# A change to a kernel

A Trainium2 kernel in raw Bass. Each change is traced through the code before it is run; then its result is given, and at the end why.

## The inputs

From the reference program:

~~~python
kernel_name = 'mk_vit_tower_postln_d1_tok_img256_r4_4946d8'
~~~

The reference program's inputs, by name, type and shape:

~~~text
x: float32 [32, 64, 64, 1]
L0_tok_p_w: float32 [3, 32]
L0_tok_p_b: float32 [32]
L0_tok_fw1: float32 [4, 32, 32, 12, 12, 2]
L0_tok_fw2: float32 [4, 32, 32, 12, 12, 2]
L0_tok_w_w: float32 [4, 32, 32]
L0_tok_w_b: float32 [4, 32]
L0_tok_bn_g: float32 [4, 32]
L0_tok_bn_b: float32 [4, 32]
L0_tok_q_w: float32 [32, 1]
L0_tok_q_b: float32 [1]
L0_attn_Wq: float32 [4, 64, 64]
L0_attn_Wk: float32 [4, 64, 64]
L0_attn_Wv: float32 [4, 64, 64]
L0_attn_Wo: float32 [4, 64, 64]
L0_attn_bo: float32 [4, 64]
L0_attn_ln1_g: float32 [4, 64]
L0_attn_ln1_b: float32 [4, 64]
L0_attn_W1: float32 [4, 64, 256]
L0_attn_b1: float32 [4, 256]
L0_attn_W2: float32 [4, 256, 64]
L0_attn_b2: float32 [4, 64]
L0_attn_ln2_g: float32 [4, 64]
L0_attn_ln2_b: float32 [4, 64]
L0_ffn_sW1: float32 [64, 64]
L0_ffn_sb1: float32 [64]
L0_ffn_sW2: float32 [64, 128]
L0_ffn_sb2: float32 [128]
L0_ffn_sW3: float32 [128, 64]
L0_ffn_sb3: float32 [64]
L0_ffn_eW1: float32 [4, 64, 128]
L0_ffn_eb1: float32 [4, 128]
L0_ffn_eW2: float32 [4, 128, 64]
L0_ffn_eb2: float32 [4, 64]
L0_ffn_eW3: float32 [4, 64, 64]
L0_ffn_eb3: float32 [4, 64]
L0_ffn_gW: float32 [64, 4]
L0_ffn_gb: float32 [4]
~~~

## The kernel

This version passes the check below. Parts that the changes do not touch are left out, as marked.

~~~python
import itertools
import numpy as np
import concourse.bass as bass
from concourse import mybir
from contextlib import ExitStack
LAYERS = 4
BATCH = 32
S = 64
CH = 32
MODES = 12
Q = 32
P = 128
# ... lines 13 to 61 left out
        for par in range(2):
# ... lines 63 to 91 left out
        both = np.einsum("jk,m->jkm", wave_x @ fx, wave_y @ fy)
# ... lines 93 to 108 left out
        pair, par = ky // 2, ky % 2
# ... lines 110 to 121 left out
        for part in range(4):
# ... lines 123 to 159 left out
def tower_kernel(nc, pixels, turned, weights, lift_rows, modes, table, grid, grid_spectra, tower_out):
# ... lines 161 to 166 left out
    KYP = MODES // 2
# ... lines 168 to 172 left out
    with ExitStack() as ctx:
        def sb(name, shape):
            return ctx.enter_context(nc.sbuf_tensor(name, shape, f32))
        def sem(name):
            return ctx.enter_context(nc.semaphore(name))
# ... lines 178 to 189 left out
        ps = ctx.enter_context(nc.psum_tensor("ps", [P, 4096], f32))
# ... lines 191 to 206 left out
        G = [A[:, 2048 * i:2048 * (i + 1)] for i in range(4)]
# ... lines 208 to 222 left out
        def bank(i, n=1):
            return ps[:, 512 * i:512 * (i + n)]
# ... lines 225 to 280 left out
        s_out = sem("s_out")
# ... lines 282 to 286 left out
        def _(sp):
# ... lines 288 to 317 left out
            sp.dma_start(kept_table, grid[:, GRID_ALL + L_TURNED:]).then_inc(s_out, 16)
            sp.wait_ge(s_out, 16)
# ... lines 320 to 322 left out
        def _(pool):
            def negate(l, ky):
                pool.wait_ge(s_rload[ky], 16 * (l + 1))
                nc.gpsimd.tensor_scalar(W[ky][:, :, 0:CH], W[ky][:, :, 0:CH], sign, 0.0, ALU.mult, ALU.add).then_inc(s_rky, 1)
# ... lines 327 to 331 left out
        def _(act):
            act.wait_ge(s_lift, 3)
            nc.scalar.copy(l_spec, bank(1)[:, 0:MODES * PAIRS]).then_inc(s_lspec, 1)
            scale, bias = small[:, 0:1], small[:, 1:2]
            for l in range(L):
                def relu(n):
                    pair = Vk[:, :, P * n:P * (n + 1)]
                    nc.scalar.activation(pair, pair, ACT.Relu, bias=bias, scale=scale).then_inc(s_relu, 1)
# ... lines 340 to 353 left out
                if l == L - 1:
# ... lines 355 to 369 left out
                    nc.scalar.activation(small[:, 10:11], small[:, 9:10], ACT.Sqrt).then_inc(s_sqrt, 1)
                    act.wait_ge(s_one, 1)
                    nc.scalar.copy(z_one[:, 0:384], bank(0)[:, 0:384]).then_inc(s_onea, 1)
                    act.wait_ge(s_oney, 1)
                    nc.scalar.copy(g_one[:, 0:512], bank(2)).then_inc(s_ga, 1)
                    act.wait_ge(s_pbias, 1)
                    act.wait_ge(s_u0, 1)
                    nc.scalar.activation(u_out[:, 0:512], bank(4), ACT.Identity, bias=small[:, 14:15], scale=1.0).then_inc(s_ua, 1)
                    break
                for q in range(OCT):
                    for r in range(4):
                        for h in range(2):
                            act.wait_ge(s_U, 2 * (UNITS * l + 4 * q + r) + h + 1)
                            nc.scalar.activation(Vm[:, 2 * h:2 * h + 2, r, 512 * q:512 * (q + 1)],
                                                 bank(half_of_u(q, r) + 2 * h, 2).rearrange("p (m n) -> p m n", m=2),
                                                 ACT.Identity, bias=w_bias[l]).then_inc(s_V, 1)
                act.wait_ge(s_bn, 3 * l + 3)
                nc.scalar.activation(small[:, 10:11], small[:, 9:10], ACT.Sqrt).then_inc(s_sqrt, 1)
        @block.vector
        def _(dve):
            chain = [0]
            def link(ins):
                chain[0] += 1
                ins.then_inc(s_chain, 1)
                dve.wait_ge(s_chain, chain[0])
            nc.vector.memset(ps[:, :], 0.0).then_inc(s_zero, 1)
# ... lines 396 to 408 left out
            def lifted(k):
# ... lines 410 to 412 left out
                for ky in range(2 * k, 2 * k + 2):
                    view = MZ[:, 512 * ky:512 * (ky + 1)].rearrange("p (i s) -> p i s", s=Q)
                    fixed = l_fixed[:, Q * ky:Q * (ky + 1)].unsqueeze(1).broadcast_to([P, PAIRS, Q])
                    nc.vector.scalar_tensor_tensor(out=view, in0=view, scalar=lift_col[:, 0:1], in1=fixed,
                                                   op0=ALU.mult, op1=ALU.add).then_inc(s_min, 1)
            for l in range(L):
# ... lines 419 to 450 left out
                if l == L - 1:
# ... lines 452 to 455 left out
                    for k in range(KYP):
# ... lines 457 to 467 left out
                        if k == 0:
# ... lines 469 to 473 left out
                            nc.vector.reduce_sum(tally[:, C_MEAN + 1:C_MEAN + 2], MZ[:, 0:32], mybir.AxisListType.X).then_inc(s_Z, 1)
# ... lines 475 to 480 left out
                    nc.vector.reduce_sum(small[:, 3:4], weighed[:, C_MEAN:C_ALL], mybir.AxisListType.X).then_inc(s_bn, 2)
# ... lines 482 to 490 left out
                    nc.vector.tensor_tensor(small[:, 15:16], small[:, 0:1], q_gain, ALU.mult).then_inc(s_p, 1)
                    dve.wait_ge(s_p, 1)
                    nc.vector.tensor_scalar(m_spectra, last_t[:, L_SPECTRA:L_SPECTRA + 48], small[:, 15:16], None,
                                            ALU.mult).then_inc(s_masks, 1)
                    dve.wait_ge(s_wp, 1)
                    link(nc.vector.tensor_copy(small[:, 17:18], bank(7)[:, 0:1]))
                    nc.vector.tensor_scalar(m_pixels, last_t[:, L_PIXELS:L_PIXELS + 256], small[:, 17:18], None,
                                            ALU.mult).then_inc(s_masks, 1)
                    link(nc.vector.tensor_tensor(small[:, 12:13], small[:, 0:1], small[:, 6:7], ALU.mult))
                    link(nc.vector.tensor_tensor(small[:, 12:13], bn_bias[l], small[:, 12:13], ALU.add))
                    nc.vector.tensor_tensor(small[:, 16:17], small[:, 12:13], q_gain, ALU.mult).then_inc(s_p, 1)
# ... lines 502 to 549 left out
                nc.vector.tensor_tensor(small[:, 4:5], small[:, 7:8], small[:, 7:8], ALU.mult).then_inc(s_bn, 1)
# ... lines 551 to 555 left out
                nc.vector.scalar_tensor_tensor(out=small[:, 1:2], in0=small[:, 0:1], scalar=small[:, 5:6], in1=bn_bias[l],
                                               op0=ALU.mult, op1=ALU.add).then_inc(s_norm, 1)
                dve.wait_ge(s_norm, l + 1)
        @block.tensor
        def _(pe):
            pe.wait_ge(s_zero, 1)
            pe.wait_ge(s_const, 96)
            nc.tensor.matmul(bank(2)[:, 0:P].rearrange("p (b c) -> p b c", b=4), lift,
                             conv_w[0].unsqueeze(1).broadcast_to([P, 4, CH]), start=True, stop=True).then_inc(s_lift, 1)
# ... lines 565 to 574 left out
            for l in range(L):
                layout = l % 2
                def forward_y(u):
# ... lines 578 to 580 left out
                    for yh in range(2):
                        for j in range(4):
                            for i in range(4):
                                rows = slice(Q * i, Q * (i + 1))
                                last = nc.tensor.matmul(bank(i)[Q * j:Q * (j + 1), :].rearrange("p (s k c) -> p s k c", s=2, k=8),
                                                        fwd_y[rows, Q * yh:Q * (yh + 1)],
                                                        T3[rows, j // 2, yh, slots, 8 * (j % 2):8 * (j % 2) + 8, :],
                                                        start=yh == 0, stop=yh == 1, tile_position=(Q * i, Q * j))
# ... lines 589 to 598 left out
                def convolve(m):
# ... lines 600 to 602 left out
                    for j in range(4):
                        for ii in range(2):
                            rows = slice(Q * (2 * (m % 2) + ii), Q * (2 * (m % 2) + ii + 1))
                            last = nc.tensor.matmul(bank(6 + ii)[Q * j:Q * (j + 1), :].rearrange("p (k n) -> p k n", k=4), conv_w[l][rows, :],
                                                    Vk[rows, 4 * j:4 * (j + 1), P * n:P * (n + 1)], start=True, stop=True,
                                                    tile_position=(rows.start, Q * j))
# ... lines 609 to 636 left out
                def grid_of(quad):
                    at = 512 * half_of_x(quad) + P * KYP
                    nc.tensor.matmul(ps[:, at:at + P], lift_w[0:64, :], grid_x[0:64, :], start=True, stop=True, tile_position=(0, 0))
                def inverse_x(quad, ks):
                    base = half_of_x(quad)
                    for k in ks:
                        for par in range(2):
                            rows = slice(64 * par, 64 * (par + 1))
                            at = 512 * (base + 2 * par) + P * k
                            last = nc.tensor.matmul(ps[:, at:at + P], MZ[rows, 1024 * k + P * quad:1024 * k + P * (quad + 1)],
                                                    inv_x[layout][rows, :], start=True, stop=True, tile_position=(64 * par, 0))
# ... lines 648 to 652 left out
                for k in range(KYP):
# ... lines 654 to 661 left out
                    for kx in range(MODES):
                        for par in range(2):
                            for kxh in range(2):
                                rows = slice(64 * kxh, 64 * (kxh + 1))
# ... lines 666 to 668 left out
                                last = nc.tensor.matmul(out.rearrange("p (i b) -> p i b", b=2),
                                                        W[ky][rows, kx, :], src, start=True, stop=True, tile_position=(64 * kxh, 64 * par))
# ... lines 671 to 673 left out
                    if l == L - 1:
# ... lines 675 to 677 left out
                        for par in range(2):
                            for kxh in range(2):
                                for ri in range(2):
                                    rows = slice(Q * (2 * kxh + ri), Q * (2 * kxh + ri + 1))
                                    at = Q * (2 * par + ri)
                                    ky = 2 * k + par
                                    src = MZ[rows, 512 * ky:512 * (ky + 1)].rearrange("p (i k b) -> p k i b", i=PAIRS, b=2)[:, 0:MODES]
                                    last = nc.tensor.matmul(bank(4 + kxh)[at:at + Q, 0:384].rearrange("p (k i b) -> p k i b", i=PAIRS, b=2),
                                                            conv_w[l][rows, :], src, start=True, stop=True, tile_position=(rows.start, at))
# ... lines 687 to 689 left out
                def unit(q, r):
                    base = half_of_u(q, r)
                    kernel, depth, back = (conv_w[l], Q, inv_y) if l else (lift_w[:, 0:CH], 1, grid_y)
                    def inverse_y(step):
                        for quad in range(2):
                            for h in range(2):
                                rows = slice(64 * h, 64 * (h + 1))
                                i = ((0, 2, 1, 3), (1, 3, 0, 2))[h][step]
                                x = Q * (16 * i + 4 * r)
                                at = 512 * (base + i) + 256 * quad + P * h
                                last = nc.tensor.matmul(ps[:, at:at + P], G[(2 * q + quad) % 4][rows, x:x + P], back[rows, :],
                                                        start=False, stop=step >= 2 and quad == 1, tile_position=(64 * h, 0))
                        return last
                    done = 2 * (UNITS * l + 4 * q + r)
                    for j in range(4):
                        for i in range(4):
                            rows = slice(Q * i, Q * i + depth)
                            nc.tensor.matmul(bank(base + i)[Q * j:Q * (j + 1), :], kernel[rows, :],
                                             Vm[rows, j, r, 512 * q:512 * (q + 1)], start=True, stop=False,
                                             tile_position=(Q * i, Q * j))
# ... lines 710 to 750 left out
            def warm(n):
                for _ in range(n):
                    nc.tensor.matmul(bank(7), first, tab[:, 0:512], start=True, stop=True)
            pe.wait_ge(s_square, 2 * PAIRS)
            warm(3)
            pe.wait_ge(s_bn, 3 * (L - 1) + 2)
            nc.tensor.matmul(bank(6)[:, 0:2], average, small[:, 2:4], start=True, stop=True).then_inc(s_join, 1)
            warm(3)
            pe.wait_ge(s_p, 1)
            nc.tensor.matmul(bank(7)[:, 0:1], last_t[0:Q, L_TURNED:], small[0:Q, 15:16], start=True, stop=True,
                             tile_position=(0, 0)).then_inc(s_wp, 1)
            pe.wait_ge(s_masks, 1)
            for k in range(KYP):
                for kxh in range(2):
                    at = Q * (k % 4)
                    last = nc.tensor.matmul(bank(kxh)[at:at + 8, 0:384], m_spectra[:, 8 * k:8 * (k + 1)],
                                            MZ[:, 1024 * k + 384 * kxh:1024 * k + 384 * (kxh + 1)],
                                            start=k < 4, stop=k >= 4 or k in (2, 3), tile_position=(0, at))
            last.then_inc(s_one, 1)
            def pixels_of(h, ks):
                for k in ks:
                    for b in range(2):
                        for kh in range(2):
                            at = 64 * b + Q * kh
                            nc.tensor.matmul(bank(4 + h)[at:at + Q, :], m_pixels[:, Q * k:Q * (k + 1)],
                                             Vk[:, 8 * kh + k, 512 * (2 * h + b):512 * (2 * h + b + 1)],
                                             start=k == 0, stop=False, tile_position=(0, at))
# ... lines 778 to 784 left out
            for h in range(2):
                for t in range(8):
                    for b in range(2):
                        for ri in range(2):
                            at = 64 * b + Q * ri
                            image = 16 * h + 8 * b + t
                            last = nc.tensor.matmul(bank(2 + h)[at:at + 2 * MODES, S * t:S * (t + 1)],
                                                    z_one[:, image:image + BATCH * (2 * MODES - 1) + 1:BATCH],
                                                    last_t[:, L_Y + S * ri:L_Y + S * (ri + 1)], start=True, stop=True, tile_position=(0, at))
# ... lines 794 to 802 left out
DEPTH = 4
EMB = 64
HEADS = 8
DH = EMB // HEADS
FF = 4 * EMB
TILES = BATCH * S // P
GROUPS = 4
GT = TILES // GROUPS
GP = GT // 2
GH = GT * HEADS
GW = GT * EMB
VW = P + 2
# ... lines 815 to 817 left out
NATURAL = 3 * P + 2 + EXPERTS
W_LN, W_B1, W_BO, W_LAYER = 896, 900, 902, 904
E_1, E_2, E_3, E_S1, E_S2, E_S3 = 0, 512, 768, 896, 1024, 1152
E_G, E_B1, E_B2, E_SB1, E_SB2, E_GB, E_B3, E_SB3, E_ALL = 1216, 1224, 1228, 1230, 1231, 1232, 1236, 1748, 1749
def token_layout(Wq, Wk, Wv, Wo, bo, ln1_g, ln1_b, W1, b1, W2, b2, ln2_g, ln2_b):
    out = np.zeros((DEPTH, P, W_LAYER), np.float32)
    for l in range(DEPTH):
        for par in range(2):
            rows = slice(EMB * par, EMB * (par + 1))
# ... lines 827 to 832 left out
            out[l, rows, W_BO] = bo[l]
            out[l, rows, W_BO + 1] = b2[l]
# ... lines 835 to 840 left out
def mixture_layout(sW1, sb1, sW2, sb2, sW3, sb3, eW1, eb1, eW2, eb2, eW3, eb3, gW, gb):
    out = np.zeros((P, E_ALL), np.float32)
    for par in range(2):
        rows = slice(EMB * par, EMB * (par + 1))
# ... lines 845 to 853 left out
            out[rows, E_B2 + ep] = eb2[2 * ep + par]
    for e in range(EXPERTS):
        out[:, E_2 + EMB * e:E_2 + EMB * (e + 1)] = eW2[e]
        out[:, E_B1 + e] = eb1[e]
        for t in range(TILES):
            at = E_B3 + EMB * (t % 8)
            out[EXPERTS * t + e, at:at + EMB] = eb3[e]
    out[:, E_S3:E_S3 + EMB] = sW3
    out[:, E_SB2] = sb2
# ... lines 863 to 869 stand in the diff
    for b, kh, i, k in itertools.product(range(2), range(2), range(4), range(8)):
        natural[b, kh, i, k, b, i, kh, k] = 1.0
    return np.concatenate([np.eye(P), own, np.eye(P) - np.kron(np.eye(2), np.full((EMB, EMB), 1.0 / EMB)), mean, prefer,
                           natural.reshape(P, P)], axis=1).astype(np.float32)
def token_kernel(nc, tower_out, layers, mixture, table, out):
    f32 = mybir.dt.float32
    ALU = mybir.AluOpType
    ACT = mybir.ActivationFunctionType
    X_AXIS = mybir.AxisListType.X
    SCALE = DH ** -0.25
    G = GROUPS
    NX = TILES * EMB
    with ExitStack() as ctx:
        def sb(name, shape):
            return ctx.enter_context(nc.sbuf_tensor(name, shape, f32))
        def sem(name):
            return ctx.enter_context(nc.semaphore(name))
        ctx.callback(shared.close)
        kept = rooms.pop()
        def in_room(i):
            return kept[:, KEPT_ALL + NX * i:KEPT_ALL + NX * (i + 1)]
        u0T = in_room(0)
        xT = in_room(1)
        sqT = in_room(2)
        h0T = in_room(3)
        hT = in_room(4)
        qs = in_room(5)
        qe = sb("qe", [P, NX])
        ks = sb("ks", [P, NX])
# ... lines 899 to 906 stand in the diff
        wsum = sb("wsum", [P, DEPTH, 4])
        bcol = sb("bcol", [P, 2 * DEPTH + 1])
        wm = sb("wm", [P, E_ALL])
        cst = sb("cst", [P, NATURAL])
        dev = sb("dev", [P, TILES])
        rdev = sb("rdev", [P, TILES])
        tiny = sb("tiny", [P, 2 + 4 * DEPTH + 3])
        st = sb("st", [P, 12, TILES])
        hst = sb("hst", [P, 4, TILES * HEADS])
        kst = sb("kst", [P, 4, TILES])
        gates = sb("gates", [P, 9, TILES * EXPERTS])
        ps = ctx.enter_context(nc.psum_tensor("tps", [P, 4096], f32))
        zT, zsq, nrm, coT, zb = qs, qe, ke, vs, ks
        ident, own, centre = (cst[:, P * i:P * (i + 1)] for i in range(3))
        mean, prefer = cst[:, 3 * P:3 * P + 2], cst[:, 3 * P + 2:3 * P + 2 + EXPERTS]
        u0, natural, first_centre = (kept[:, a:b] for a, b in ((KEPT_TOKENS, KEPT_TABLE), (KEPT_TABLE, KEPT_TABLE + P),
                                                               (KEPT_TABLE + P, KEPT_ALL)))
        def bank(g, i, at=0, n=GW):
            return ps[:, 512 * (2 * g + i) + at:512 * (2 * g + i) + at + n]
        def part(a, g, k=1):
            return a[:, k * GW * g:k * GW * (g + 1)]
        def stat(i, g):
            return st[:, i, GT * g:GT * (g + 1)]
# ... lines 930 to 937 left out
        s_bcol = sem("s_bcol")
        s_bc = sem("s_bc")
# ... lines 940 to 944 left out
        s_rb = sem("s_rb")
        s_tiny = sem("s_tiny")
        s_h0 = sem("s_h0")
        s_h = sem("s_h")
        s_kq = sem("s_kq")
        s_ks = sem("s_ks")
        s_qs = sem("s_qs")
        s_ke = sem("s_ke")
        s_qe = sem("s_qe")
# ... lines 954 to 963 stand in the diff
        s_oT = sem("s_oT")
        s_wo = sem("s_wo")
        s_x = sem("s_x")
        s_ff = sem("s_ff")
        s_gl = sem("s_gl")
        s_ff2 = sem("s_ff2")
        s_zsq = sem("s_zsq")
        s_zvar = sem("s_zvar")
        s_zdev = sem("s_zdev")
# ... lines 973 to 1002 left out
        h1 = sb("h1", [P, 18 * 512])
        h2 = sb("h2", [P, 12 * 512])
# ... lines 1005 to 1007 left out
        HALF = NX // 2
        def mbank(i, n=HALF):
            return ps[:, 512 * (i % 8):512 * (i % 8) + n]
# ... lines 1011 to 1025 left out
        def _(sp):
# ... lines 1027 to 1029 left out
            for h in range(2):
                sp.wait_ge(s_nrm, h + 1)
                for b in range(2):
                    rows, at = slice(S * b, S * (b + 1)), BATCH // 2 * h + 8 * b
                    sp.dma_start(out[at:at + 8].rearrange("t x y -> x t y"),
# ... lines 1035 to 1037 left out
        def _(pool):
            for l in range(DEPTH):
                for which in range(2):
                    pool.wait_ge(s_wl[l], 16)
                    for g in range(G):
                        pool.wait_ge(s_h0, (2 * l + which) * G + g + 1)
                        gain, bias = (wl[:, l, W_LN + 2 * which + i:W_LN + 2 * which + i + 1] for i in range(2))
                        nc.gpsimd.tensor_scalar(part(hT, g), part(h0T, g), gain, bias, ALU.mult, ALU.add).then_inc(s_h, 1)
            for g in range(G):
                pool.wait_ge(s_x, (2 * DEPTH - 2) * G + g + 1)
                nc.gpsimd.tensor_tensor(part(zb, g), part(xT, g), part(u0T, g), ALU.add).then_inc(s_zb, 1)
        @block.scalar
        def _(act):
            nc.scalar.dma_start(cst[:, :], table[:, 0:NATURAL]).then_inc(s_cst, 16)
            nc.scalar.dma_start(wl[:, 0, :], layers[0]).then_inc(s_wl[0], 16)
            for g in range(G):
                act.wait_ge(s_utr, g + 1)
                nc.scalar.copy(part(h0T, g), bank(g, 0)).then_inc(s_uraw, 1)
            act.wait_ge(s_tiny, 1)
            def deviation(n, ready, done):
                for g in range(G):
                    act.wait_ge(ready, n * G + g + 1)
                    nc.scalar.activation(dev[:, GT * g:GT * (g + 1)], bank(g, 0, 0, GT), ACT.Sqrt,
                                         bias=tiny[:, 0:1]).then_inc(done, 1)
            loads = [0]
            def preload(f):
                loads[0] += 1
                nc.scalar.activation(tiny[:, 1 + loads[0]:2 + loads[0]], tiny[:, 0:1], f)
            def square(l, which):
                for g in range(G):
                    n = 2 * l + which
                    if n:
                        act.wait_ge(s_x, (n - 1) * G + g + 1)
                    else:
                        act.wait_ge(s_u0T, g + 1)
                    nc.scalar.activation(part(sqT, g), part(xT if n else u0T, g), ACT.Square).then_inc(s_sq, 1)
            for l in range(DEPTH):
                preload(ACT.Sqrt)
# ... lines 1076 to 1096 stand in the diff
                for g in range(G):
                    act.wait_ge(s_ff, l * G + g + 1)
                    for c in range(2):
                        nc.scalar.activation(part(gl, g, 4)[:, 2 * GW * c:2 * GW * (c + 1)].rearrange("p (a n) -> p a n", a=2),
                                             bank(g, 0, 0, 1024).rearrange("p (a n) -> p a n", a=2)[:, :, GW * c:GW * (c + 1)],
                                             ACT.Gelu, bias=wl[:, l, W_B1 + c:W_B1 + c + 1]).then_inc(s_gl, 1)
            preload(ACT.Sqrt)
            for g in range(G):
                act.wait_ge(s_x, (2 * DEPTH - 1) * G + g + 1)
                nc.scalar.activation(part(sqT, g), part(xT, g), ACT.Square).then_inc(s_zsq, 1)
            deviation(0, s_zvar, s_zdev)
            preload(ACT.Exp)
# ... lines 1109 to 1120 left out
            nc.scalar.copy(coT[:, 0:P], mbank(MT, P)).then_inc(s_coT, 1)
# ... lines 1122 to 1126 left out
            preload(ACT.Sqrt)
# ... lines 1128 to 1130 left out
            for h in range(2):
                act.wait_ge(s_evar, h + 1)
                nc.scalar.activation(dev[:, 8 * h:8 * (h + 1)], mbank(MV + 3 * h, 8), ACT.Sqrt,
                                     bias=tiny[:, 0:1]).then_inc(s_edev, 1)
        @block.vector
        def _(dve):
            chain = [0]
            def link(ins):
                chain[0] += 1
                ins.then_inc(s_link, 1)
# ... lines 1141 to 1147 stand in the diff
            def centre_layer(l):
                dve.wait_ge(s_wl[l], 16)
                wo = wl[:, l, W_O:W_O + P].rearrange("p (a e) -> p a e", e=EMB)
                w2 = wl[:, l, W_2:W_2 + P].rearrange("p (a e) -> p a e", e=EMB)
                for i, w in enumerate((wo, w2)):
                    total = wsum[:, l, 2 * i:2 * i + 2]
                    link(nc.vector.reduce_sum(total, w, X_AXIS))
                    last = nc.vector.scalar_tensor_tensor(out=w, in0=total.unsqueeze(2).broadcast_to([P, 2, EMB]), scalar=-1.0 / EMB,
                                                          in1=w, op0=ALU.mult, op1=ALU.add)
                    last.then_inc(s_wcen, 1)
            def scaled(l, which):
                for g in range(G):
                    n = 2 * l + which
                    dve.wait_ge(s_ln, n * G + g + 1)
                    nc.vector.reciprocal(rdev[:, GT * g:GT * (g + 1)], dev[:, GT * g:GT * (g + 1)]).then_inc(s_r, 1)
                for g in range(G):
                    dve.wait_ge(s_rb, n * G + g + 1)
                    nc.vector.tensor_tensor(part(h0T, g), part(xT if n else u0T, g), bank(g, 0), ALU.mult).then_inc(s_h0, 1)
            def residual(l, which, done, b):
                for g in range(G):
# ... lines 1168 to 1171 left out
                    nc.vector.scalar_tensor_tensor(out=part(xT, g), in0=bank(g, b), scalar=bcol[:, 2 * l + which:2 * l + which + 1],
                                                   in1=part(zb if last_one else xT if l or which else u0T, g),
                                                   op0=ALU.add, op1=ALU.add).then_inc(s_x, 1)
            def centre_mixture():
                dve.wait_ge(s_wm, 16)
                third = [(wm[:, at:at + EMB * n].rearrange("p (n c) -> p n c", c=EMB), n) for at, n in ((E_3, 2), (E_S3, 1), (E_B3, 8))]
                for i, (w, n) in enumerate(third):
                    total = st[:, i, 0:n]
                    link(nc.vector.reduce_sum(total, w, X_AXIS))
                    nc.vector.scalar_tensor_tensor(out=w, in0=total.unsqueeze(2).broadcast_to([P, n, EMB]), scalar=-1.0 / EMB,
                                                   in1=w, op0=ALU.mult, op1=ALU.add).then_inc(s_scen, 1)
            for l in range(DEPTH):
# ... lines 1184 to 1191 stand in the diff
                    kmax = kst[:, 0, GT * g:GT * (g + n)].rearrange("p (g i) -> p g i", g=n)
                    hmax = hst[:, 0, GH * g:GH * (g + n)].rearrange("p (g h) -> p g h", g=n)
                    link(nc.vector.reduce_max(kmax, k4, X_AXIS))
                    nc.vector.tensor_tensor(ks[:, GW * g:GW * (g + n)].rearrange("p (g i n) -> p g i n", g=n, n=S), k4,
                                            kmax.unsqueeze(3).broadcast_to([P, n, GT, S]), ALU.subtract).then_inc(s_ks, n)
                    link(nc.vector.reduce_max(hmax, q4, X_AXIS))
                    nc.vector.tensor_tensor(qs[:, GW * g:GW * (g + n)].rearrange("p (g h d) -> p g h d", g=n, d=DH), q4,
                                            hmax.unsqueeze(3).broadcast_to([P, n, GH, DH]), ALU.subtract).then_inc(s_qs, n)
                for g in (0, 2):
# ... lines 1201 to 1227 stand in the diff
                if l + 1 < DEPTH:
                    centre_layer(l + 1)
                if l == 0:
                    centre_mixture()
                residual(l, 1, s_ff2, 0)
            for g in range(G):
                dve.wait_ge(s_zdev, g + 1)
                nc.vector.reciprocal(rdev[:, GT * g:GT * (g + 1)], dev[:, GT * g:GT * (g + 1)]).then_inc(s_zr, 1)
            for g in range(G):
                dve.wait_ge(s_zrb, g + 1)
                dve.wait_ge(s_x, (2 * DEPTH - 1) * G + g + 1)
                nc.vector.tensor_tensor(part(hT, g), part(xT, g), bank(g, 0), ALU.mult).then_inc(s_nT, 1)
# ... lines 1240 to 1244 left out
            def spread(i):
                return st[:, i, :].unsqueeze(2).broadcast_to(te)
            dve.wait_ge(s_sb3, 1)
            nc.vector.tensor_copy(bcol[:, 2 * DEPTH:2 * DEPTH + 1], mbank(5, 1)).then_inc(s_sb3, 1)
            link(nc.vector.tensor_tensor(gate(2), mbank(7, TILES * EXPERTS).rearrange("p (t e) -> p t e", e=EXPERTS),
                                         wm[:, E_GB:E_GB + EXPERTS].unsqueeze(1).broadcast_to(te), ALU.add))
            link(nc.vector.reduce_max(st[:, 9, :], gate(2), X_AXIS))
            nc.vector.tensor_tensor(gate(0), gate(2), spread(9), ALU.subtract).then_inc(s_glog, 1)
            dve.wait_ge(s_gexp, 1)
            link(nc.vector.reduce_sum(st[:, 9, :], gate(1), X_AXIS))
            link(nc.vector.reciprocal(st[:, 10, :], st[:, 9, :]))
            link(nc.vector.tensor_tensor(gate(2), gate(1), spread(10), ALU.mult))
            def pick_first(values, best, top, chosen):
                link(nc.vector.tensor_tensor(gate(4), gate(values), spread(best), ALU.is_ge))
                link(nc.vector.tensor_tensor(gate(4), gate(4), prefer.unsqueeze(1).broadcast_to(te), ALU.mult))
                link(nc.vector.reduce_max(st[:, top, :], gate(4), X_AXIS))
                link(nc.vector.tensor_tensor(gate(chosen), gate(4), spread(top), ALU.is_ge))
            link(nc.vector.reduce_max(st[:, 9, :], gate(2), X_AXIS))
            pick_first(2, 9, 11, 3)
            link(nc.vector.scalar_tensor_tensor(out=gates[:, 5, :], in0=gates[:, 3, :], scalar=-2.0, in1=gates[:, 2, :],
                                                op0=ALU.mult, op1=ALU.add))
            link(nc.vector.reduce_max(st[:, 10, :], gate(5), X_AXIS))
# ... lines 1267 to 1270 left out
            link(nc.vector.reciprocal(st[:, 10, :], st[:, 9, :]))
            link(nc.vector.tensor_tensor(gate(4), gate(6), spread(8), ALU.mult))
            link(nc.vector.tensor_tensor(gate(4), gate(4), gate(3), ALU.add))
            nc.vector.tensor_tensor(gate(7), gate(4), spread(10), ALU.mult)
            nc.vector.tensor_tensor(gate(8), gate(4), spread(10), ALU.mult).then_inc(s_coef, 1)
# ... lines 1276 to 1279 left out
            for half in range(2):
                for n in range(4):
# ... lines 1282 to 1285 left out
                    nc.vector.tensor_tensor(dst, dst, mbank(MC[4 * half + n]), ALU.mult).then_inc(s_hs, 1)
# ... lines 1287 to 1292 left out
            for h in range(2):
                dve.wait_ge(s_m3, h + 1)
                nc.vector.scalar_tensor_tensor(out=zT[:, HALF * h:HALF * (h + 1)], in0=mbank(M3 + h), scalar=bcol[:, 2 * DEPTH:2 * DEPTH + 1],
                                               in1=hT[:, HALF * h:HALF * (h + 1)], op0=ALU.add, op1=ALU.add).then_inc(s_zT, 1)
            for h in range(2):
                dve.wait_ge(s_edev, h + 1)
                link(nc.vector.reciprocal(rdev[:, 8 * h:8 * (h + 1)], dev[:, 8 * h:8 * (h + 1)]))
                dve.wait_ge(s_etr, h + 1)
                nc.vector.tensor_tensor(nrm[:, HALF * h:HALF * (h + 1)].rearrange("p (t e) -> p t e", e=EMB),
                                        mbank(MO + h).rearrange("p (t e) -> p t e", e=EMB),
                                        rdev[:, 8 * h:8 * (h + 1)].unsqueeze(2).broadcast_to([P, 8, EMB]), ALU.mult).then_inc(s_nrm, 1)
        @block.tensor
        def _(pe):
            for g in range(G):
                for t in range(GP):
                    last = nc.tensor.matmul(bank(g, 0, P * t, P), part(u0, g)[:, P * t:P * (t + 1)], natural, start=True, stop=True)
                last.then_inc(s_utr, 1)
            for g in range(G):
# ... lines 1311 to 1319 stand in the diff
                return last
            def spread_over_features(g):
                for t in range(GP):
                    for par in range(2):
                        r = rdev[:, GT * g + 2 * t + par:GT * g + 2 * t + par + 1].broadcast_to([P, EMB])
                        last = nc.tensor.matmul(bank(g, 0, P * t, P)[EMB * par:EMB * (par + 1), :], r, ident, start=True, stop=True)
                return last
            def variance(l, which):
                n = 2 * l + which
                for g in range(G):
                    pe.wait_ge(s_sq, n * G + g + 1)
                    token_variance(g).then_inc(s_var, 1)
                for g in range(G):
                    pe.wait_ge(s_r, n * G + g + 1)
                    spread_over_features(g).then_inc(s_rb, 1)
# ... lines 1335 to 1391 stand in the diff
                    pe.wait_ge(s_h, (2 * l + 1) * G + g + 1)
                    for c in range(2):
                        for par in range(2):
                            rows = slice(EMB * par, EMB * (par + 1))
                            last = nc.tensor.matmul(bank(g, par, GW * c), w[rows, W_1 + P * c:W_1 + P * (c + 1)],
                                                    part(hT, g)[rows, :], start=True, stop=True, tile_position=(EMB * par, 0))
                    last.then_inc(s_ff, 1)
                pe.wait_ge(s_wcen, 2 * l + 2)
                for g in range(G):
                    pe.wait_ge(s_gl, 2 * (l * G + g + 1))
                    for c in range(2):
                        for par in range(2):
                            last = nc.tensor.matmul(bank(g, 0)[EMB * par:EMB * (par + 1), :], w[:, W_2 + EMB * c:W_2 + EMB * (c + 1)],
                                                    part(gl, g, 4)[:, GW * (2 * c + par):GW * (2 * c + par + 1)],
# ... lines 1406 to 1414 left out
            nc.tensor.matmul(mbank(5, 1), centre, wm[:, E_SB3:E_SB3 + 1], start=True, stop=True).then_inc(s_sb3, 1)
# ... lines 1416 to 1421 left out
            def freed(at):
                was = at - 8
# ... lines 1424 to 1431 left out
            def first_layer(i):
# ... lines 1433 to 1437 left out
                if i < 16:
                    half, e, par = i // 8, (i // 2) % 4, i % 2
                    rows = slice(EMB * par, EMB * (par + 1))
                    last = nc.tensor.matmul(mbank(M1 + i), wm[rows, E_1 + HID * e:E_1 + HID * (e + 1)],
                                            hT[rows, HALF * half:HALF * (half + 1)], start=True, stop=True, tile_position=(EMB * par, 0))
# ... lines 1443 to 1457 left out
            nc.tensor.transpose(mbank(MT, P), gates[:, 7:9, :].rearrange("p a n -> p (a n)"), ident).then_inc(s_ctr, 1)
# ... lines 1459 to 1468 left out
            def shared_second(i):
                half, par = (i - 4) // 2, i % 2
                rows = slice(EMB * par, EMB * (par + 1))
                freed(M2[i])
                free_after(s_m1v, s_m1a, first_v, 17 + half)
                nc.tensor.matmul(mbank(M2[i]), wm[rows, E_S2:E_S2 + P], h1[rows, HALF * (16 + half):HALF * (17 + half)],
                                 start=True, stop=True, tile_position=(EMB * par, 0)).then_inc(s_m2, 1)
            def tile_of(half, par, n):
                return 8 * half + 2 * n + par
            def spread_gates(half):
                for ep in range(2):
                    for par in range(2):
                        freed(MC[4 * half + 2 * ep + par])
                    for n in range(4):
                        for par in range(2):
                            at = EMB * par + Q * half
                            rows = slice(at, at + Q)
                            for e2 in range(2):
                                one = EMB * par + EXPERTS * tile_of(half, par, n) + 2 * ep + e2
                                last = nc.tensor.matmul(mbank(MC[4 * half + 2 * ep + par])[EMB * e2:EMB * (e2 + 1), P * n:P * (n + 1)],
                                                        ident[rows, one:one + 1].broadcast_to([Q, EMB]), coT[rows, 0:P],
                                                        start=True, stop=True, tile_position=(at, EMB * e2))
# ... lines 1491 to 1502 left out
            for half in range(2):
# ... lines 1504 to 1506 left out
                for ep in range(2):
                    for par in range(2):
                        at = HALF * (8 * half + 2 * ep + par)
                        nc.tensor.matmul(dst[par], wm[:, E_3 + EMB * ep:E_3 + EMB * (ep + 1)], h2[:, at:at + HALF], start=ep == 0, stop=False)
                for par in range(2):
                    at = HALF * (4 + 2 * half + par)
                    nc.tensor.matmul(dst[par], wm[:, E_S3:E_S3 + EMB], h2[:, at:at + HALF], start=False, stop=False)
                rows = slice(Q * half, Q * (half + 1))
                for n in range(4):
                    for par in range(2):
                        at = E_B3 + EMB * (tile_of(half, par, n) % 8)
                        last = nc.tensor.matmul(dst[par][:, P * n:P * (n + 1)], wm[rows, at:at + EMB], coT[rows, 0:P],
                                                start=False, stop=n == 3, tile_position=(Q * half, EMB * par))
                last.then_inc(s_m3, 1)
            for h in range(2):
                pe.wait_ge(s_zT, h + 1)
                for t in range(4 * h, 4 * (h + 1)):
                    last = nc.tensor.transpose(mbank(MO + h)[:, P * (t % 4):P * (t % 4 + 1)], zT[:, P * t:P * (t + 1)], ident)
# ... lines 1525 to 1559 left out
~~~

## The check

Each version is built for the chip and then run in the instruction-level simulator with its race detector on. The run must end, and the outputs must be finite and agree with the reference within bounds. A version can fail by a data race, a semaphore race, a deadlock, NaN or inf, wrong values, a read of memory that it has not written, or a refusal by the build. The simulator fills memory that was never written with NaN and refuses most reads of bytes that still belong to an earlier tile.

## Change 1, to the kernel above

~~~diff
--- before.py
+++ after.py
@@ -863,7 +863,7 @@
     out[:, E_GB:E_GB + EXPERTS] = gb
     return out
 def token_constants():
-    own = np.kron(np.eye(2 * HEADS), np.ones((DH, DH)))
+    own = np.tile(np.kron(np.eye(HEADS), np.ones((DH, DH))), (2, 2))
     mean = np.kron(np.eye(2), np.full((EMB, 1), 1.0 / EMB))
     prefer = np.tile(np.arange(EXPERTS, 0.0, -1.0), (P, 1))
     natural = np.zeros((2, 2, 4, 8, 2, 4, 2, 8))
@@ -899,8 +899,8 @@
         ke = sb("ke", [P, NX])
         kqT = sb("kqT", [P, GROUPS, 2, GW])
         vs = sb("vs", [P, TILES // 2 * VW])
-        vt = vs[:, :].rearrange("p (n e) -> p n e", e=VW)
-        cx = sb("cx", [P, 2 * NX])
+        vt = vs[:, :].rearrange("p (n a e) -> p n a e", a=2, e=EMB + 1)
+        cx = sb("cx", [P, NX])
         oT = sb("oT", [P, NX])
         gl = sb("gl", [P, 4 * NX])
         wl = sb("wl", [P, DEPTH, W_LAYER])
@@ -954,10 +954,15 @@
         s_v = sem("s_v")
         s_vs = sem("s_vs")
         s_ones = sem("s_ones")
+        s_hsum = sem("s_hsum")
         s_qn = sem("s_qn")
         s_ktr = sem("s_ktr")
         s_qtr = sem("s_qtr")
-        s_kqT = sem("s_kqT")
+        s_kT = sem("s_kT")
+        s_qT = sem("s_qT")
+        s_qTv = sem("s_qTv")
+        s_krec = sem("s_krec")
+        s_oTv = sem("s_oTv")
         s_ctx = sem("s_ctx")
         s_cx = sem("s_cx")
         s_out = sem("s_attn")
@@ -1076,21 +1081,43 @@
                 square(l, 0)
                 deviation(2 * l, s_var, s_ln)
                 preload(ACT.Exp)
-                for g in range(G):
+                def k_exponential(g):
                     act.wait_ge(s_ks, l * G + g + 1)
                     nc.scalar.activation(part(ke, g), part(ks, g), ACT.Exp, scale=SCALE).then_inc(s_ke, 1)
+                def q_exponential(g):
                     act.wait_ge(s_qs, l * G + g + 1)
                     nc.scalar.activation(part(qe, g), part(qs, g), ACT.Exp, scale=SCALE).then_inc(s_qe, 1)
+                def v_copy(g):
                     act.wait_ge(s_v, l * G + g + 1)
-                    nc.scalar.copy(vt[:, GP * g:GP * (g + 1), 0:P], bank(g, 1).rearrange("p (t e) -> p t e", e=P)).then_inc(s_vs, 1)
-                for g in range(G):
+                    nc.scalar.copy(vt[:, GP * g:GP * (g + 1), :, 0:EMB],
+                                   bank(g, 1).rearrange("p (t a e) -> p t a e", t=GP, a=2)).then_inc(s_vs, 1)
+                def k_copy(g):
                     act.wait_ge(s_ktr, l * G + g + 1)
+                    nc.scalar.copy(kqT[:, g, 0, :], bank(g, 1, GW)).then_inc(s_kT, 1)
+                for g in range(2):
+                    k_exponential(g)
+                    q_exponential(g)
+                    v_copy(g)
+                for g in range(2, G):
+                    v_copy(g)
+                for g in range(2):
+                    k_copy(g)
+                for g in range(2, G):
+                    k_exponential(g)
+                for g in range(2, G):
+                    q_exponential(g)
+                    k_copy(g)
+                preload(ACT.Sqrt)
+                for g in range(G - 1):
+                    act.wait_ge(s_krec, 2 * l + g // 2 + 1)
                     act.wait_ge(s_qtr, l * G + g + 1)
-                    nc.scalar.copy(kqT[:, g].rearrange("p a n -> p (a n)"), bank(g, 0, 0, 2 * GW)).then_inc(s_kqT, 1)
-                preload(ACT.Sqrt)
+                    for i in range(GT):
+                        last = nc.scalar.activation(kqT[:, g, 1, S * i:S * (i + 1)], bank(g, 0, GW + S * i, S), ACT.Identity,
+                                                    scale=kst[:, 2, GT * g + i:GT * g + i + 1])
+                    last.then_inc(s_qT, 1)
                 for g in range(G):
                     act.wait_ge(s_out, l * G + g + 1)
-                    nc.scalar.copy(part(oT, g), bank(g, 0)).then_inc(s_oT, 1)
+                    nc.scalar.copy(part(oT, g)[0:EMB, :], bank(g, 0)[0:EMB, :]).then_inc(s_oT, 1)
                 square(l, 1)
                 deviation(2 * l + 1, s_var, s_ln)
                 preload(ACT.Gelu)
@@ -1141,7 +1168,7 @@
                 dve.wait_ge(s_link, chain[0])
             dve.wait_ge(s_cst, 16)
             nc.vector.memset(tiny[:, 0:1], EPS).then_inc(s_tiny, 1)
-            nc.vector.memset(vt[:, :, P:VW], 1.0).then_inc(s_ones, 1)
+            nc.vector.memset(vt[:, :, :, EMB:EMB + 1], 1.0).then_inc(s_ones, 1)
             for g in range(G):
                 dve.wait_ge(s_ucen, g + 1)
                 nc.vector.tensor_copy(part(u0T, g), bank(g, 1)).then_inc(s_u0T, 1)
@@ -1184,8 +1211,12 @@
                 scaled(l, 0)
                 if l == 0:
                     centre_layer(0)
+                dve.wait_ge(s_bcol, l + 1)
+                nc.vector.tensor_copy(bcol[:, 2 * l:2 * l + 2], bank(3, 1, GW, 2)).then_inc(s_bc, 1)
                 for g, n in ((0, 1), (1, 1), (2, 2)):
                     dve.wait_ge(s_kq, l * G + g + n)
+                    if n == 2:
+                        dve.wait_ge(s_vs, l * G + g + 1)
                     both = ps[:, 1024 * g:1024 * (g + n)].rearrange("p (g n) -> p g n", g=n)
                     k4 = both[:, :, 0:GW].rearrange("p g (i n) -> p g i n", n=S)
                     q4 = both[:, :, GW:2 * GW].rearrange("p g (h d) -> p g h d", d=DH)
@@ -1201,27 +1232,34 @@
                     dve.wait_ge(s_qe, l * G + g + 2)
                     q3 = qe[:, GW * g:GW * (g + 2)].rearrange("p (h d) -> p h d", d=DH)
                     hsum, hrec = hst[:, 1, GH * g:GH * (g + 2)], hst[:, 2, GH * g:GH * (g + 2)]
-                    link(nc.vector.reduce_sum(hsum, q3, X_AXIS))
+                    nc.vector.reduce_sum(hsum, q3, X_AXIS).then_inc(s_hsum, 1)
+                    for of in range(g, g + 2):
+                        dve.wait_ge(s_ctx, l * G + of + 1)
+                    sums = ps[:, 1024 * g:1024 * (g + 2)].rearrange("p (g b n) -> p g b n", g=2, b=2)[:, :, :, EMB:EMB + EMB + 2:EMB + 1]
+                    krec = kst[:, 2, GT * g:GT * (g + 2)].rearrange("p (g t b) -> p g b t", g=2, b=2)
+                    nc.vector.reciprocal(krec, sums).then_inc(s_krec, 1)
+                    dve.wait_ge(s_hsum, 2 * l + g // 2 + 1)
                     link(nc.vector.reciprocal(hrec, hsum))
                     nc.vector.tensor_tensor(qs[:, GW * g:GW * (g + 2)].rearrange("p (h d) -> p h d", d=DH), q3,
                                             hrec.unsqueeze(2).broadcast_to([P, 2 * GH, DH]), ALU.mult).then_inc(s_qn, 2)
-                def context(g, b, t):
-                    return bank(g, b, VW * t, P)
-                for first_g, n in ((0, 1), (1, 3)):
-                    for g in range(first_g, first_g + n):
-                        dve.wait_ge(s_ctx, l * G + g + 1)
-                    sums = ps[:, 1024 * first_g:1024 * (first_g + n)].rearrange("p (g b n) -> p g b n", g=n, b=2)[:, :, :, P:P + VW + 1:VW]
-                    krec = kst[:, 2, GT * first_g:GT * (first_g + n)].rearrange("p (g t b) -> p g b t", g=n, b=2)
-                    link(nc.vector.reciprocal(krec, sums))
-                    for g in range(first_g, first_g + n):
-                        for t in range(GP):
-                            for b in range(2):
-                                i = GT * g + 2 * t + b
-                                last = nc.vector.scalar_tensor_tensor(out=cx[:, P * i:P * (i + 1)], in0=context(g, b, t),
-                                                                      scalar=kst[:, 2, i:i + 1], in1=own, op0=ALU.mult, op1=ALU.mult)
-                        last.then_inc(s_cx, 1)
-                dve.wait_ge(s_bcol, l + 1)
-                nc.vector.tensor_copy(bcol[:, 2 * l:2 * l + 2], bank(3, 1, 0, 2)).then_inc(s_bc, 1)
+                for g in range(G):
+                    dve.wait_ge(s_ctx, l * G + g + 1)
+                    if g == 2:
+                        dve.wait_ge(s_qtr, l * G + G)
+                        dve.wait_ge(s_krec, 2 * l + 2)
+                        scale = kst[:, 2, GT * (G - 1):GT * G].unsqueeze(2).broadcast_to([P, GT, S])
+                        nc.vector.tensor_tensor(kqT[:, G - 1, 1, :].rearrange("p (i s) -> p i s", s=S),
+                                                bank(G - 1, 0, GW).rearrange("p (i s) -> p i s", s=S), scale, ALU.mult).then_inc(s_qTv, 1)
+                    if g < G - 1:
+                        dve.wait_ge(s_qT, l * (G - 1) + g + 1)
+                    context = ps[:, 1024 * g:1024 * (g + 1)].rearrange("p (b n) -> p b n", b=2)[:, :, 0:VW]
+                    nc.vector.tensor_tensor(part(cx, g).rearrange("p (t b n) -> p b t n", b=2, n=EMB),
+                                            context.rearrange("p b (t n) -> p b t n", t=GP)[:, :, :, 0:EMB],
+                                            own[:, 0:EMB].unsqueeze(1).unsqueeze(1).broadcast_to([P, 2, GP, EMB]),
+                                            ALU.mult).then_inc(s_cx, 1)
+                for g in range(G):
+                    dve.wait_ge(s_out, l * G + g + 1)
+                    nc.vector.tensor_copy(part(oT, g)[EMB:P, :], bank(g, 1)[EMB:P, :]).then_inc(s_oTv, 1)
                 dve.wait_ge(s_bc, l + 1)
                 residual(l, 0, s_wo, 1)
                 scaled(l, 1)
@@ -1311,9 +1349,9 @@
                 pe.wait_ge(s_uraw, g + 1)
                 nc.tensor.matmul(bank(g, 1), first_centre, part(h0T, g), start=True, stop=True).then_inc(s_ucen, 1)
             pe.wait_ge(s_cst, 16)
-            def warm(n):
+            def warm(n, g, i, at):
                 for _ in range(n):
-                    nc.tensor.matmul(bank(0, 1, GW), centre, cst[:, 0:GW], start=True, stop=True)
+                    nc.tensor.matmul(bank(g, i, at), centre, cst[:, 0:GW], start=True, stop=True)
             def token_variance(g):
                 for t in range(GP):
                     last = nc.tensor.matmul(bank(g, 0, 2 * t, 2), part(sqT, g)[:, P * t:P * (t + 1)], mean, start=True, stop=True)
@@ -1335,57 +1373,67 @@
             for l in range(DEPTH):
                 w = wl[:, l, :]
                 if l:
-                    warm(2)
+                    warm(2, 0, 1, GW)
                 variance(l, 0)
                 pe.wait_ge(s_wl[l], 16)
+                nc.tensor.matmul(bank(3, 1, GW, 2), centre, w[:, W_BO:W_BO + 2], start=True, stop=True).then_inc(s_bcol, 1)
                 for g in range(G):
                     pe.wait_ge(s_h, 2 * l * G + g + 1)
                     h = part(hT, g)
                     nc.tensor.matmul(bank(g, 0), w[:, W_K:W_K + P], h, start=True, stop=True)
+                    if g == G - 1:
+                        pe.wait_ge(s_bc, l + 1)
                     for i, done in enumerate((s_kq, s_v)):
                         for t in range(GP):
                             last = nc.tensor.matmul(bank(g, i, GW * (1 - i))[:, P * t:P * (t + 1)], h[:, P * t:P * (t + 1)],
                                                     w[:, W_QV + P * i:W_QV + P * (i + 1)], start=True, stop=True)
                         last.then_inc(done, 1)
-                pe.wait_ge(s_vs, l * G + 1)
-                for g in range(G):
-                    pe.wait_ge(s_ke, l * G + g + 1)
-                    pe.wait_ge(s_qs, l * G + g + 1)
-                    for t in range(GP):
-                        last = nc.tensor.transpose(bank(g, 0, P * t, P), part(ke, g)[:, P * t:P * (t + 1)], ident)
-                    last.then_inc(s_ktr, 1)
-                    if g % 2:
-                        warm(3 if g == 1 else 2)
+                pe.wait_ge(s_ones, 1)
+                for first_g in (0, 2):
+                    pe.wait_ge(s_qs, l * G + first_g + 2)
+                    for g in range(first_g, first_g + 2):
+                        pe.wait_ge(s_vs, l * G + g + 1)
+                        pe.wait_ge(s_ke, l * G + g + 1)
+                        for t in range(GP):
+                            last = nc.tensor.transpose(bank(g, 1, GW + P * t, P), part(ke, g)[:, P * t:P * (t + 1)], ident)
+                        last.then_inc(s_ktr, 1)
+                    warm(2, first_g, 0, 0)
+                    for g in range(first_g, first_g + 2):
+                        pe.wait_ge(s_kT, l * G + g + 1)
+                        for t in range(GP):
+                            for b in range(2):
+                                for par in range(2):
+                                    rows = slice(S * b, S * (b + 1))
+                                    at = P * t + EMB * par
+                                    last = nc.tensor.matmul(bank(g, b, (EMB + 1) * t, EMB + 1)[EMB * par:EMB * (par + 1), :],
+                                                            kqT[rows, g, 0, at:at + EMB], vt[rows, GP * g + t, par, :],
+                                                            start=True, stop=True, tile_position=(S * b, EMB * par))
+                        last.then_inc(s_ctx, 1)
                 for g in range(G):
                     pe.wait_ge(s_qn, l * G + g + 1)
                     for t in range(GP):
                         last = nc.tensor.transpose(bank(g, 0, GW + P * t, P), part(qs, g)[:, P * t:P * (t + 1)], ident)
                     last.then_inc(s_qtr, 1)
                     if g == 1:
-                        warm(4)
-                pe.wait_ge(s_ones, 1)
-                for g in range(G):
-                    pe.wait_ge(s_kqT, l * G + g + 1)
-                    pe.wait_ge(s_vs, l * G + g + 1)
-                    for t in range(GP):
-                        for b in range(2):
-                            rows = slice(S * b, S * (b + 1))
-                            last = nc.tensor.matmul(bank(g, b, VW * t, VW), kqT[rows, g, 0, P * t:P * (t + 1)],
-                                                    vt[rows, GP * g + t, :], start=True, stop=True,
-                                                    tile_position=(S * b, 0))
-                    last.then_inc(s_ctx, 1)
+                        pe.wait_ge(s_krec, 2 * l + 2)
+                        warm(2, 3, 1, GW)
                 for g in range(G):
                     pe.wait_ge(s_cx, l * G + g + 1)
+                    if g < G - 1:
+                        pe.wait_ge(s_qT, l * (G - 1) + g + 1)
+                    else:
+                        pe.wait_ge(s_qTv, l + 1)
                     for i in range(GT):
-                        last = nc.tensor.matmul(bank(g, 0, S * i, S), part(cx, g, 2)[:, P * i:P * (i + 1)],
-                                                kqT[:, g, 1, S * i:S * (i + 1)], start=True, stop=True)
+                        for par in range(2):
+                            rows = slice(EMB * par, EMB * (par + 1))
+                            last = nc.tensor.matmul(bank(g, par, S * i, S)[rows, :], part(cx, g)[rows, EMB * i:EMB * (i + 1)],
+                                                    kqT[rows, g, 1, S * i:S * (i + 1)], start=True, stop=True,
+                                                    tile_position=(EMB * par, EMB * par))
                     last.then_inc(s_out, 1)
-                nc.tensor.matmul(bank(3, 1, 0, 2), centre, w[:, W_BO:W_BO + 2], start=True, stop=True).then_inc(s_bcol, 1)
                 pe.wait_ge(s_wcen, 2 * l + 1)
                 for g in range(G):
                     pe.wait_ge(s_oT, l * G + g + 1)
-                    if g == G - 1:
-                        pe.wait_ge(s_bc, l + 1)
+                    pe.wait_ge(s_oTv, l * G + g + 1)
                     nc.tensor.matmul(bank(g, 1), w[:, W_O:W_O + P], part(oT, g), start=True, stop=True).then_inc(s_wo, 1)
                 variance(l, 1)
                 for g in range(G):
~~~

### Trace

1. Hunks in order.
- `own` becomes an 8-block diagonal of ones tiled (2, 2).
- `vt` is viewed as (n, a=2, e=65), and `cx` shrinks to NX columns.
- Semaphores: `s_kqT` goes; `s_hsum`, `s_kT`, `s_qT`, `s_qTv`, `s_krec` and `s_oTv` come.
- ACT splits exp, V copy and K copy. It scales q^T by `kst[:, 2]` for groups 0 to 2 and copies only the lower half of `oT`.
- DVE: memset of column 64, early `bcol` copy, an `s_vs` wait, reciprocals moved up, masked context over two banks, and the upper half of `oT`.
- PE: `warm` takes a place, the bias matmul moves to bank 7 columns 256..257, K transposes go to bank 2g+1 columns 256..511, and context and output matmuls become 64x64 tiles.

2. Shapes. GROUPS=4, GT=4, GP=2, GW=256, VW=130. `vs` has 8*130=1040 columns, which equals 8*2*65. `GP * g + t` runs 0..7. The V copy goes from [P,2,2,64] to [P,2,2,64]. Column 64 of each slot comes from the memset, PE waits `s_ones`, and the copy writes 0:64 only, so later layers keep the ones.

3. Is the context arithmetic right? `part(hT, g)` holds partitions (par, feature) and columns (i, s), with i=2t+b. V lies at partitions (b, s), columns (t, par, e). The transposed `ke` lies at (b, s), columns 128t+64par+d. The matmul uses rows 64b, `at = P * t + EMB * par` and `vt[rows, GP * g + t, par, :]`. Its output at partitions (par, d), bank 2g+b, columns 65t..65t+64 is one image's context plus its k sum. For t=1 the range is 65..129, inside VW.

4. Sums. `EMB:EMB + EMB + 2:EMB + 1` is 64:130:65, giving columns 64 and 129. The shape is [P,2,2,2] in (g, b, t), and `krec` has the same shape, with index 4g+2t+b=4g+i. All 128 partitions were written by par 0 and 1, so there is no unwritten read. Each sum is at least 1 because the maximum was subtracted.

5. Mask and output. Context is [P, b, t, 64]; `cx` is viewed as (t b n) and permuted to (b, t, n). `own[:, 0:EMB]` gives row d of each half its head's block, and both halves match. Only one tensor input is PSUM. q^T lies at (par, d), columns 64i+s, so multiplying by `kst[:, 2, GT*g+i]` per partition puts 1/sum on the contracted index d, as the formula needs. The output lands at partitions (par, e), banks 2g+par. ACT copies bank 2g rows 0..63 and DVE bank 2g+1 rows 64..127, so `oT` is whole.

6. Can two row tiles write one bank together? The Trainium skill's PSUM page warns that different row tiles may not. In context, row tile 64b writes bank 2g+b. In output, row tile 64par writes bank 2g+par. A bank therefore sees one row tile in either phase, and both par tiles of a context bank are column tiles. Every product has `start=True, stop=True`, so cleared bits harm no sum.

7. Bias place. PE writes bank 7 after `variance(l, 0)`. At l=0, DVE's copy out of bank 7 is behind `s_u0T`, which `s_sq` 4 covers. At l=1..3, gelu's reads are behind the `s_gl` waits. DVE then reads bank 7 while PE may write banks 0 to 6. Before Q and V of group 3, PE takes `s_bc` l+1; the K product before it is in bank 6. DVE reaches the copy after `scaled`, which needs only earlier PE work, so there is no cycle.

8. K phase, l=0. PE waits `s_qs` 2, `s_vs` 1, `s_ke` 1, then writes bank 1 columns 256..511; the V read of bank 1 is finished. Group 1 writes bank 3 after `s_vs` 2. `warm(2, 0, 0, 0)` writes bank 0, whose DVE reads ended with `s_qs` 2; DVE may now be in banks 4 and 6, and ACT in 5 and 7. Context g waits `s_kT` g+1, so ACT has left bank 2g+1. For first_g=2, `s_qs` 4 frees banks 4 and 6, `s_vs` 3 and 4 free 5 and 7, and DVE's first reciprocal reads banks 0..3.

9. Is there a cycle? ACT order is k0 q0 v0 k1 q1 v1 v2 v3, copies 0 and 1, k2 k3, q2 copy2, q3 copy3. V 2 and 3 need only projections. DVE's pair (2,2) needs `s_vs` 3, reached after exps 0 and 1, which its own earlier trips feed. DVE then needs `s_ctx` 2, which needs copies 0 and 1; these precede every later exp. Copy2 needs `s_ktr` 3, from `s_ke` 3. DVE's second pair needs `s_qe` 4 and `s_ctx` 4, neither needing its later work. No cycle.

10. Does PE overwrite bank 0 while DVE reads sums? The q transpose waits `s_qn` 1. That increment is on a DVE operation after the reciprocal, and the sequencing between them waits `s_hsum` and the link. The PSUM page describes the VectorE queue as strict FIFO, and the VectorE page has the next operation wait for the pipe to empty. The order holds.

11. ACT and DVE on bank 2g: ACT's q read takes `s_krec` 2l+g//2+1 and `s_qtr`. DVE's context read for g=0,1,2 takes `s_qT` 3l+g+1. For g=3, DVE reads q itself during trip g=2, behind `s_qtr` 4l+4 and `s_krec` 2l+2, while ACT is at most in bank 4. PE's `warm(2, 3, 1, GW)` hits bank 7 after `s_krec` 2l+2; DVE's bank 7 context read follows `s_qtr` 4, which PE issues after that warm, and matmuls complete in order. `s_krec` also covers DVE's same-engine read of `kst`.

12. Output matmul g: `s_cx` frees both banks' context, and `s_qT` or `s_qTv` l+1 frees the q half. The W_O product into bank 2g+1 waits `s_oTv`, and `s_oT` covers the lower half. Rewrites of `cx`, `kqT` and `kst` in layer l+1 follow `s_out` and `s_qT`. `s_hsum` counts 2 a layer, matching 2l+g//2+1. Preloads stay four a layer, so `tiny` fits.

13. Left out: the rest of the mixture, where a use of the old `warm` or of `cx` could hide, and the total semaphore count (plus five). Printed lines show no such use.

14. Weighing: no fault was found. The riskiest new access is DVE's context read of banks 2g and 2g+1 beside ACT's q read, closed by `dve.wait_ge(s_qT, l * (G - 1) + g + 1)`. The forecast is a pass.

Verdict before the run: it passes the check (chance of passing: 87 in 100).

### Result

The version passed the check. It also gave the right result on a Trainium2 chip.

## Why change 1 passed

A near version failed with a data race:

~~~text
PsumBankConflict: PSUM bank conflict (core 0): DVE READ(tps) and the earlier Activation READ(tps) both use PSUM bank 0, partitions 0-31, and nothing orders them: the earlier instruction is Activation instruction #227 and engine DVE is only synchronized with Activation instructions through #222.
Prior Instruction I-6415 : ACT Activation out=[dt.float32@kqT_set+448:[[2048, 128], [1, 64]]] in=[dt.float32@tps_set+448:[[4096, 128], [1, 64]], 0, dt.float32@kst_set+35:[[64, 128], [1, 1]], 0] func=ActivationFunctionType.Identity  update:S[s_qT]++1
[cut]
~~~

From that version to this one (the hunks that bear on the fault; 4 others are left out):

~~~diff
--- before.py
+++ after.py
@@ -1105,9 +1106,8 @@
                     k_exponential(g)
                 for g in range(2, G):
+                    q_exponential(g)
                     k_copy(g)
-                for g in range(2, G):
-                    q_exponential(g)
                 preload(ACT.Sqrt)
-                for g in range(G):
+                for g in range(G - 1):
                     act.wait_ge(s_krec, 2 * l + g // 2 + 1)
                     act.wait_ge(s_qtr, l * G + g + 1)
@@ -1244,6 +1244,13 @@
                                             hrec.unsqueeze(2).broadcast_to([P, 2 * GH, DH]), ALU.mult).then_inc(s_qn, 2)
                 for g in range(G):
-                    dve.wait_ge(s_qtr, l * G + g + 1)
                     dve.wait_ge(s_ctx, l * G + g + 1)
+                    if g == 2:
+                        dve.wait_ge(s_qtr, l * G + G)
+                        dve.wait_ge(s_krec, 2 * l + 2)
+                        scale = kst[:, 2, GT * (G - 1):GT * G].unsqueeze(2).broadcast_to([P, GT, S])
+                        nc.vector.tensor_tensor(kqT[:, G - 1, 1, :].rearrange("p (i s) -> p i s", s=S),
+                                                bank(G - 1, 0, GW).rearrange("p (i s) -> p i s", s=S), scale, ALU.mult).then_inc(s_qTv, 1)
+                    if g < G - 1:
+                        dve.wait_ge(s_qT, l * (G - 1) + g + 1)
                     context = ps[:, 1024 * g:1024 * (g + 1)].rearrange("p (b n) -> p b n", b=2)[:, :, 0:VW]
                     nc.vector.tensor_tensor(part(cx, g).rearrange("p (t b n) -> p b t n", b=2, n=EMB),
~~~

The delicate place is bank 2g. ACT reads q^T there from `bank(g, 0, GW + S * i, S)`, and DVE reads the context in columns 0..63 and 65..128 of the same bank. The PSUM page says any two engines on one bank and quadrant collide, two reads included. That rule decides the case, and the message applies it.

For groups 0 to 2 the order comes from `dve.wait_ge(s_qT, l * (G - 1) + g + 1)`, counted against one `s_qT` increment per group from ACT's `for g in range(G - 1)`. Group 3 needs no such wait: DVE scales it itself, behind `s_qtr` and `s_krec`.

The near version had only `s_qtr` and `s_ctx` before the context read. `s_qtr` says that PE has written q^T, not that ACT has read it. The message's ACT read starts at `tps_set+448`, which is 256 + 64·3, so g=0, i=3. Its scale `kst_set+35` is 2·16 + 3, the same group. It carries the `s_qT` increment that DVE did not await. The DVE instruction is not printed; it is likely the context read of trip g=0.

The trace in hindsight. Step 11 decided it: it named ACT's q read, DVE's context read and the `s_qT` wait between them.

Step 10 overstates one support: "the VectorE page has the next operation wait for the pipe to empty". That page adds that a next op which is not held starts earlier. The order there rests on the in-order queue and on `link(nc.vector.reciprocal(hrec, hsum))`, issued after the `krec` reciprocal and completed before the operation that increments `s_qn`.

Step 13 rested on left-out lines. The pass settles its doubts about an unseen use of `warm` or `cx` and about five more semaphores.

To carry over. When a change lets ACT and DVE each read a different column range of one PSUM bank and quadrant, check that one is ordered after the other's completion, for example by a wait on its semaphore, directly or through PE; a wait for the PE write that feeds both does not by itself order the two reads.
